# A change to a kernel

A Trainium2 kernel in Tile for eight cores. Each change is traced through the code before it is run; then its result is given, and at the end why.

## The inputs

From the reference program:

~~~python
kernel_name = 'mk_conv_seq_d2_conv_nchw96_r2_13c71b'
~~~

The reference program's inputs, by name, type and shape, before any split over the cores:

~~~text
x: bfloat16 [16, 48, 32, 32]
L0_conv_fc1_w: bfloat16 [48, 48]
L0_conv_fc1_b: bfloat16 [48]
L0_conv_fc1_s: bfloat16 [48]
L0_conv_fc1_t: bfloat16 [48]
L0_conv_ew: bfloat16 [96, 96]
L0_conv_eb: bfloat16 [96]
L0_conv_es: bfloat16 [96]
L0_conv_et: bfloat16 [96]
L0_conv_fc2_w: bfloat16 [48, 96]
L0_conv_fc2_b: bfloat16 [48]
L0_conv_fc2_s: bfloat16 [48]
L0_conv_fc2_t: bfloat16 [48]
L1_conv_w_f: bfloat16 [192, 96, 3, 3]
L1_conv_b_f: bfloat16 [192]
L1_conv_w_b: bfloat16 [192, 96, 3, 3]
L1_conv_b_b: bfloat16 [192]
L1_conv_w_proj: bfloat16 [48, 96]
L1_conv_gamma: bfloat16 [48]
L1_conv_beta: bfloat16 [48]
~~~

## The kernel

This version passes the check below.

~~~python
from contextlib import ExitStack
import numpy as np
from concourse import mybir
import concourse.bass as bass
F32 = mybir.dt.float32
BF = mybir.dt.bfloat16
U32 = mybir.dt.uint32
U16 = mybir.dt.uint16
AF = mybir.ActivationFunctionType
OP = mybir.AluOpType
AX = mybir.AxisListType
def input_shard_spec():
    return {"x": (("core_a", "core_b", "hbm"), None, None, None)}
def _consts():
    p = np.arange(128)
    eye = np.eye(128, dtype=np.float32)
    off = {}
    cols = []
    n = 0
    def put(name, a):
        nonlocal n
        off[name] = (n, n + a.shape[1])
        cols.append(a.astype(np.float32))
        n += a.shape[1]
    put("I", eye)
    put("IH", 0.5 * eye)
    put("IQ", 0.25 * eye)
    i2 = (p[:, None] % 64 == np.arange(64)[None]).astype(np.float32)
    put("I2", i2)
    put("BO", np.where(eye > 0, -4096.0, -0.5 * (p[:, None] // 64 == p[None] // 64)))
    put("MK", np.repeat((p[:, None] % 8 == np.arange(8)[None]).astype(np.float32), 64, axis=1))
    sel = np.zeros((128, 8, 128), np.float32)
    for q in range(128):
        sel[q, (q % 64) // 8, (q // 64) * 64:(q // 64) * 64 + 64] = 1
    nA = n
    put("SEL", sel.reshape(128, 1024))
    r = np.zeros((128, 2, 128), np.float32)
    r[np.arange(48), 0, np.arange(48)] = 1
    r[np.arange(48), 1, 64 + np.arange(48)] = 1
    put("R", r.reshape(128, 256))
    cb = np.concatenate(cols, 1)
    import ml_dtypes
    cb = cb.astype(ml_dtypes.bfloat16)
    cmb = ((p[:, None] % 64 == p[None] % 64) & (p[:, None] % 64 < 48)) / 16.0
    cf = np.concatenate([eye, (p % 64)[:, None], cmb], 1).astype(np.float32)
    return cb, off, cf, nA
def kernel(tc, ins, outs):
    nc = tc.nc
    out = outs[0][:, :, :, :]
    pe, act, dve, pool, sp = nc.tensor, nc.scalar, nc.vector, nc.gpsimd, nc.sync
    ET = mybir.EngineType
    cbn, off, cfn, nA = _consts()
    cbd = nc.inline_tensor(cbn, "kcb")
    cfd = nc.inline_tensor(cfn, "kcf")
    idd = [nc.dram_tensor("idx_scratch%d" % i, (2, 4096), BF) for i in range(2)]
    ins = {k: v[tuple(slice(None) for _ in v.shape)] for k, v in ins.items()}
    x = ins["x"]
    with tc.tile_pool(name="c", bufs=1) as cp, tc.tile_pool(name="w", bufs=2) as wp, \
            tc.tile_pool(name="za", bufs=2, space=bass.MemoryType.PSUM) as zap, \
            tc.tile_pool(name="zb", bufs=2, space=bass.MemoryType.PSUM) as zbp, \
            tc.tile_pool(name="pw", bufs=1, space=bass.MemoryType.PSUM) as pw_pool, \
            tc.tile_pool(name="ps", bufs=3, space=bass.MemoryType.PSUM) as pp, \
            tc.manual_schedule(engines={ET.PE, ET.Activation, ET.DVE, ET.Pool, ET.SP}):
        def ps(name):
            return pp.tile([128, 512], F32, name=name, tag="w")
        def psa(name):
            return zap.tile([128, 512], F32, name=name, tag="za")
        def psb(name):
            return zbp.tile([128, 512], F32, name=name, tag="zb")
        act.preload_act_table_set("sqrt_and_others")
        dm = cp.tile([128, 512], BF, name="dm")
        dve.memset(dm[:], 0.0)
        x2 = cp.tile([96, 2, 32, 32], BF, name="x2")
        xs = x.rearrange("b c h w -> c b (h w)")
        act.dma_start(out=x2[0:48].rearrange("c b h w -> c b (h w)"), in_=xs)
        act.dma_start(out=x2[48:96].rearrange("c b h w -> c b (h w)"), in_=xs)
        cb = cp.tile([128, cbn.shape[1]], BF, name="cb")
        fw = cp.tile([48, 48], BF, name="fw")
        cf = cp.tile([128, cfn.shape[1]], F32, name="cf")
        prm = {}
        def pcol(name, key, rows, n, q=sp):
            t_ = cp.tile([128, 1], BF, name="prm_" + name)
            prm[name] = t_
            if len(rows) == 2:
                dve.memset(t_[:], 0.0)
            for r0 in rows:
                q.dma_start(out=t_[r0:r0 + n], in_=ins[key].unsqueeze(1))
        x1 = cp.tile([128, 32, 2, 34], BF, name="x1")
        hs = cp.tile([128, 32, 2, 34], BF, name="hs")
        WX = cp.tile([128, 3, 4, 128], BF, name="WX")
        WH = cp.tile([128, 3, 4, 128], BF, name="WH")
        BA = cp.tile([128, 2, 8, 2, 96], BF, name="BA")
        WcT = cp.tile([98, 2, 96], BF, name="WcT")
        xw = cp.tile([98, 2, 8, 2, 64], BF, name="xw")
        F = cp.tile([96, 2, 128], BF, name="F")
        PJ = cp.tile([128, 2, 128], BF, name="PJ")
        xn = cp.tile([128, 2, 8, 48], F32, name="xn")
        ysb = cp.tile([128, 4, 2, 4, 32], BF, name="ysb")
        xg = cp.tile([128, 4, 2, 4, 32], BF, name="xg")
        ally = cp.tile([128, 8, 4, 256], BF, name="ally")
        allx = cp.tile([128, 8, 1024], BF, name="allx")
        alls = cp.tile([128, 8, 2], F32, name="alls")
        wpj = cp.tile([48, 128], BF, name="wpj")
        snd = cp.tile([128, 2], F32, name="snd")
        mh = cp.tile([128, 1], F32, name="mh")
        sp.dma_start(out=fw[:], in_=ins["L0_conv_fc1_w"])
        pcol("fs", "L0_conv_fc1_s", (0,), 48)
        pcol("fb", "L0_conv_fc1_b", (0,), 48, pool)
        pcol("ft", "L0_conv_fc1_t", (0,), 48, pool)
        sp.dma_start(out=cb[:, 0:576], in_=cbd[:, 0:576])
        ewt = cp.tile([96, 96], BF, name="ewt")
        sp.dma_start(out=ewt[:], in_=ins["L0_conv_ew"])
        pcol("es", "L0_conv_es", (0,), 96)
        pcol("eb", "L0_conv_eb", (0,), 96)
        pcol("et", "L0_conv_et", (0,), 96)
        wraw = cp.tile([128, 4 * 864], BF, name="wraw")
        for d, k in enumerate(("L1_conv_w_f", "L1_conv_w_b")):
            src = ins[k].rearrange("(g o) i a b -> o g (i a b)", g=4)
            dst = wraw[:].rearrange("p (g f) -> p g f", g=4)
            sp.dma_start(out=dst[64 * d:64 * d + 48], in_=src)
        sp.dma_start(out=cf[:], in_=cfd[:])
        sp.dma_start(out=cb[:, 576:nA], in_=cbd[:, 576:nA])
        sp.dma_start(out=cb[:, nA:], in_=cbd[:, nA:])
        f2w = cp.tile([48, 96], BF, name="f2w")
        sp.dma_start(out=f2w[:], in_=ins["L0_conv_fc2_w"])
        pcol("s2", "L0_conv_fc2_s", (0, 64), 48)
        pcol("b2", "L0_conv_fc2_b", (0, 64), 48)
        pcol("t2", "L0_conv_fc2_t", (0, 64), 48)
        dve.memset(wpj[:], 0.0)
        sp.dma_start(out=wpj[:].rearrange("o (d c) -> o d c", d=2)[:, :, 0:48],
                     in_=ins["L1_conv_w_proj"].rearrange("o (d c) -> o d c", d=2))
        pcol("ga", "L1_conv_gamma", (0, 64), 48)
        pcol("be", "L1_conv_beta", (0, 64), 48)
        def C(name, rows=slice(None)):
            a, b = off[name]
            return cb[rows, a:b]
        def P(name, n=128):
            return prm[name][0:n]
        I = C("I")
        IF = cf[:, 0:128]
        jcol = cf[:, 128:129]
        CMB = cf[:, 129:257]
        warm = pw_pool.tile([128, 512], F32, name="warm")
        def dummy(k=1, n=208):
            for _ in range(k):
                pe.matmul(warm[:, 0:n], lhsT=dm[:, 0:128], rhs=dm[:, 0:n], start=True, stop=True)
        whl = cp.tile([96, 3, 98], BF, name="whl")
        Ts = [None] * 33
        Ts[0] = wp.tile([112, 4, 64], F32, name="T", bufs=3)
        dve.memset(whl[:, 1, 96:98], 0.0)
        dve.memset(Ts[0][:, 3], 0.0)
        AS = [cp.tile([112, 64], F32, name="AS%d" % c) for c in range(2)]
        for c in range(2):
            dve.memset(AS[c][:], 0.0)
        dve.memset(snd[:], 0.0)
        dve.memset(mh[:], 1e-5)
        pool.memset(xw[96:98].rearrange("p a b c d -> p (a b c d)").bitcast(U32), 0x3F803F80)
        pool.memset(F[:].rearrange("p a b -> p (a b)").bitcast(U32), 0)
        pool.memset(PJ[:].rearrange("p a b -> p (a b)").bitcast(U32), 0)
        pool.memset(WX[:].rearrange("p a b c -> p (a b c)").bitcast(U32), 0)
        pool.memset(WH[:].rearrange("p a b c -> p (a b c)").bitcast(U32), 0)
        def pads(t_):
            v_ = t_[:].rearrange("p s b w -> p (s b) w")
            pool.memset(v_[0:128, :, 0:34:33], 0.0)
        dummy(k=22)
        x2v = x2[:].rearrange("c b (wr r) (wc k) -> c b wr r wc k", wr=4, wc=4)
        WR = [(0, 3), (1, 2)]
        def xwcopy(hf, w, fn):
            for b in range(2):
                o_ = xw[0:96, hf, 4 * b:4 * b + 4, w, :].rearrange("p q (r k) -> p r q k", r=8)
                fn(o_, x2v[:, b, WR[hf][w]])
        xwcopy(0, 0, dve.tensor_copy)
        xwcopy(0, 1, act.copy)
        xwcopy(1, 0, pool.tensor_copy)
        xwcopy(1, 1, pool.tensor_copy)
        pls = {}
        def lstm_mm(i, al):
            xh, kw = divmod(i, 3)
            pl = al("pl")
            for g in range(4):
                o0 = g * 864 + xh * 432
                sc = ("IH" if g != 2 else "I") if xh == 0 else ("IQ" if g != 2 else "IH")
                for d in range(2):
                    r = slice(64 * d, 64 * d + 48)
                    src = wraw[r, o0:o0 + 432].rearrange("p (i k) -> p i k", k=9)[:, :, 3 + kw]
                    pe.matmul(pl[r, g * 48:g * 48 + 48], lhsT=src, rhs=C(sc)[r, 64 * d:64 * d + 48], start=True, stop=True)
            pls[i] = pl
        def lstm_ev(i, ds=(0, 1), cp_=None):
            cp_ = cp_ or act.copy
            xh, kw = divmod(i, 3)
            Wd = (WX, WH)[xh]
            plv = pls[i][:, 0:192].rearrange("p (g o) -> p g o", g=4)
            if 0 in ds:
                cp_(Wd[0:48, kw, :, 0:48], plv[0:48])
            if 1 in ds:
                cp_(Wd[64:112, kw, :, 64:112], plv[64:112])
        weffb = cp.tile([48, 49], F32, name="weffb")
        dve.tensor_scalar(weffb[:, 0:48], fw[:], P("fs", 48), None, OP.mult)
        dve.tensor_scalar(weffb[:, 48:49], P("fb", 48), P("fs", 48), P("ft", 48), OP.mult, OP.add)
        whm = cp.tile([48, 98], BF, name="whm")
        dve.tensor_copy(whm[:, 0:48], weffb[:, 0:48])
        dve.tensor_copy(whm[:, 96:97], weffb[:, 48:49])
        dve.tensor_tensor(whm[:, 48:96], weffb[:, 0:48], whm[:, 0:48], OP.subtract)
        dve.tensor_tensor(whm[:, 97:98], weffb[:, 48:49], whm[:, 96:97], OP.subtract)
        pw = ps("pw")
        pe.matmul(pw[0:98, 0:48], lhsT=whm[:], rhs=I[0:48, 0:48], start=True, stop=True)
        W1T = cp.tile([98, 48], BF, name="W1T")
        act.copy(W1T[:], pw[0:98, 0:48])
        for d, k in enumerate(("L1_conv_b_f", "L1_conv_b_b")):
            bsrc = ins[k].rearrange("(u g o) -> u g o", u=1, g=4)
            sp.dma_start(out=WX[48:49, 1, :, 64 * d:64 * d + 48], in_=bsrc)
            sp.dma_start(out=WX[49:50, 1, 2, 64 * d:64 * d + 48], in_=bsrc[:, 2])
        def pair_ap(hf, p, k=98):
            return xw[0:k, hf, p].rearrange("p w n -> p (w n)")
        ss = cp.tile([128, 2, 8], F32, name="ss")
        mx = cp.tile([128, 2, 8], F32, name="mx")
        rn = cp.tile([128, 2, 8], F32, name="rn")
        sqv = cp.tile([128, 2, 8], F32, name="sqv")
        nods, sqs, Dqs, xnTs, Gs = [], [], [], [], [[], []]
        for hf in range(2):
            nd = ps("nd")
            ndv = nd[:, 0:384].rearrange("p (q c) -> p q c", q=8)
            for p in range(8):
                pe.matmul(ndv[:, p], lhsT=pair_ap(hf, p), rhs=W1T[:], start=(p == 0), stop=True, skip_group_check=True)
            nods.append(ndv)
        for hf in range(2):
            sq = wp.tile([128, 384], F32, name="sq")
            act.activation(sq[:], nods[hf], AF.Square)
            sqs.append(sq)
        def norms(hf):
            dve.tensor_reduce(ss[:, hf], sqs[hf][:].rearrange("p (q c) -> p q c", q=8), AX.X, OP.add)
            dve.tensor_scalar(mx[:, hf], ss[:, hf], 1e-24, None, OP.max)
            dve.tensor_scalar(sqv[:, hf], ss[:, hf], 1e24, 1.0, OP.mult, OP.min)
            act.activation(mx[:, hf], mx[:, hf], AF.Sqrt)
            dve.tensor_scalar(sqv[:, hf], sqv[:, hf], 1.0 / 64, None, OP.add)
            Dq = wp.tile([128, 8, 64], BF, name="Dq")
            pool.tensor_tensor(Dq[:], C("I2").unsqueeze(1).to_broadcast([128, 8, 64]),
                               sqv[:, hf].unsqueeze(2).to_broadcast([128, 8, 64]), OP.mult)
            Dqs.append(Dq)
        def normalize(hf):
            dve.reciprocal(rn[:, hf], mx[:, hf])
            for j in range(2):
                q = slice(4 * j, 4 * j + 4)
                dve.tensor_tensor(xn[:, hf, q], nods[hf][:, q], rn[:, hf, q].unsqueeze(2).to_broadcast([128, 4, 48]), OP.mult)
        def transp(hf, js=(0, 1)):
            if len(xnTs) <= hf:
                xnTs.append([[wp.tile([128, 4, 64], F32, name="xnT%d%d" % (j, w)) for w in range(2)] for j in range(2)])
            xnT = xnTs[hf]
            for j in js:
                pts = [(psa, psb)[j]("pt") for w in range(2)]
                for p in range(4):
                    for w in range(2):
                        r = slice(64 * w, 64 * w + 64)
                        ptv = pts[w][:, 0:256].rearrange("p (q n) -> p q n", q=4)
                        pe.matmul(ptv[64 * w:64 * w + 48, p], lhsT=xn[r, hf, 4 * j + p, :], rhs=IF[r, r], start=True, stop=True)
                for w in range(2):
                    r = slice(64 * w, 64 * w + 48)
                    (act.copy if w == 0 or hf == 1 else dve.tensor_copy)(
                        xnT[j][w][r], pts[w][r, 0:256].rearrange("p (q n) -> p q n", q=4))
        def gram_dq(hf, j):
            G = (psb if hf == 1 else ps)("G")
            Gv = G[:, 0:256].rearrange("p (q m) -> p q m", q=4)
            pe.matmul(Gv, lhsT=C("BO"), rhs=Dqs[hf][:, 4 * j:4 * j + 4], start=True, stop=False, skip_group_check=True)
            Gs[hf].append(Gv)
        def gram(hf, j):
            for p in range(4):
                for w in range(2):
                    a = xnTs[hf][j][w][64 * w:64 * w + 48, p]
                    pe.matmul(Gs[hf][j][64 * w:64 * w + 64, p], lhsT=a, rhs=a, start=False, stop=True, skip_group_check=True)
        esb = cp.tile([96, 1], F32, name="esb")
        pe1 = psa("pe1")
        eT = cp.tile([48, 3, 96], F32, name="eT")
        wc = cp.tile([96, 3, 49], F32, name="wc")
        bA = cp.tile([96, 1], F32, name="bA")
        for j in range(2):
            pe.matmul(pe1[0:48, j * 96:j * 96 + 96], lhsT=ewt[:, 48 * j:48 * j + 48], rhs=I[0:96, 0:96], start=True, stop=True)
        esf = cp.tile([96, 1], F32, name="esf")
        pool.tensor_copy(esf[:], P("es", 96))
        pool.tensor_scalar(esb[:], P("eb", 96), P("es", 96), P("et", 96), OP.mult, OP.add)
        act.copy(eT[:, 2], pe1[0:48, 0:96])
        act.copy(eT[:, 1], pe1[0:48, 96:192])
        norms(0)
        dve.tensor_tensor(eT[:, 0], eT[:, 2], eT[:, 1], OP.subtract)
        dummy(k=13)
        lstm_mm(0, psb)
        lstm_ev(0)
        normalize(0)
        pe2 = ps("pe2")
        for j in range(3):
            pe.matmul(pe2[0:96, 49 * j:49 * j + 49], lhsT=eT[:, j], rhs=weffb[:], start=True, stop=True)
        act.activation(wc[:].rearrange("p a b -> p (a b)"), pe2[0:96, 0:147], AF.Identity, scale=esf[:])
        norms(1)
        transp(0, (0,))
        transp(0, (1,))
        normalize(1)
        gram_dq(0, 0)
        gram_dq(0, 1)
        dummy(k=3)
        gram(0, 0)
        gram(0, 1)
        act.preload_act_table_set("gelu_and_others")
        pool.tensor_copy(whl[:, :, 0:48], wc[:, :, 0:48])
        pool.tensor_tensor(whl[:, :, 48:96], wc[:, :, 0:48], whl[:, :, 0:48], OP.subtract)
        pool.tensor_tensor(bA[:], wc[:, 2, 48:49], esb[:], OP.add)
        for j in (0,):
            pool.tensor_copy(whl[:, j, 96:97], bA[:])
            pool.tensor_tensor(whl[:, j, 97:98], bA[:], whl[:, j, 96:97], OP.subtract)
        pool.memset(x1[32:64].rearrange("p a b c -> p (a b c)").bitcast(U32), 0x3F003F00)
        pads(x1)
        ibs, v8s, i8s = [], [], []
        OH1 = cp.tile([128, 8, 512], BF, name="OH1")
        idxB = cp.tile([128, 2, 8, 512], BF, name="idxB")
        Ds = [None, None]
        idxTs = [None, None]
        for hf in range(2):
            v8s.append(cp.tile([128, 8, 8], F32, name="v8_%d" % hf))
            i8s.append(cp.tile([128, 8, 8], U32, name="i8_%d" % hf))
        def topk(hf, p, lag=1):
            if p < 8:
                dve.max(v8s[hf][:, p], Gs[hf][p // 4][:, p % 4])
            if p >= lag:
                dve.max_index(i8s[hf][:, p - lag], v8s[hf][:, p - lag], Gs[hf][(p - lag) // 4][:, (p - lag) % 4])
        ibt, pit = {}, {}
        def idx_ib(hf):
            ibt[hf] = wp.tile([128, 64], BF, name="ib")
            dve.tensor_copy(ibt[hf][:], i8s[hf][:].rearrange("p a b -> p (a b)"))
        def idx_pi(hf):
            pit[hf] = psa("pi")
            for w in range(2):
                r = slice(64 * w, 64 * w + 64)
                pe.matmul(pit[hf][r, 0:64], lhsT=ibt[hf][r, :], rhs=I[r, r], start=True, stop=True)
        def idx_ev(hf):
            idxT = wp.tile([128, 64], BF, name="idxT")
            (dve.tensor_copy if hf == 0 else act.copy)(idxT[:], pit[hf][:, 0:64])
            sp.dma_start(out=idd[hf][:, :].rearrange("w (q n) -> (w q) n", n=64), in_=idxT[:])
            idxTs[hf] = idxT
        def idx_bcast(hf, p0, p1):
            for w in range(2):
                srcd = idd[hf][w:w + 1, 512 * p0:512 * p1].to_broadcast([64, 512 * (p1 - p0)])
                sp.dma_start(out=idxB[64 * w:64 * w + 64, hf, p0:p1].rearrange("p a b -> p (a b)"), in_=srcd)
        def make_D(hf):
            D = wp.tile([128, 8, 64], BF, name="D")
            dve.tensor_tensor(D[:], idxTs[hf][:].unsqueeze(1).to_broadcast([128, 8, 64]),
                              C("MK").rearrange("p (a b) -> p a b", a=8), OP.mult)
            Ds[hf] = D
        pf = [None]
        def fc2_weights():
            f2s = cp.tile([48, 96], BF, name="f2s")
            pool.tensor_scalar(f2s[:], f2w[:], P("s2", 48), None, OP.mult)
            pf = psa("pf")
            pe.matmul(pf[0:96, 0:48], lhsT=f2s[:], rhs=I[0:48, 0:48], start=True, stop=True)
            act.copy(F[:, 0, 0:48], pf[0:96, 0:48])
            act.copy(F[:, 1, 64:112], pf[0:96, 0:48])
        be2 = cp.tile([112, 1], F32, name="be2")
        def proj_weights():
            pj = ps("pj")
            pe.matmul(pj[:, 0:48], lhsT=wpj[:], rhs=C("IH")[0:48, 0:48], start=True, stop=True)
            act.copy(PJ[0:48, 0, 0:48], pj[0:48, 0:48])
            act.copy(PJ[64:112, 0, 64:112], pj[64:112, 0:48])
            dve.tensor_copy(PJ[0:48, 1, 64:112], pj[0:48, 0:48])
            dve.tensor_copy(PJ[64:112, 1, 0:48], pj[64:112, 0:48])
        for p in range(10):
            topk(0, p, 2)
        pads(hs)
        pool.memset(ysb[96:128].rearrange("p a b c d -> p (a b c d)").bitcast(U32), 0)
        transp(1, (0,))
        transp(1, (1,))
        pe3 = psa("pe3")
        for j in range(2):
            pe.matmul(pe3[0:98, 96 * j:96 * j + 96], lhsT=whl[:, j], rhs=I[0:96, 0:96], start=True, stop=True)
        act.copy(WcT[:], pe3[0:98, 0:192].rearrange("p (a b) -> p a b", a=2))
        lstm_mm(1, psa)
        lstm_ev(1)
        gram_dq(1, 0)
        gram(1, 0)
        def half_ops(hf, modes):
            ops = []
            st = {}
            def add(eng, cost, fn, *a):
                ops.append((eng, cost, fn, a))
            hm = wp.tile([96, 8, 2, 64], BF, name="hm")
            hmT = wp.tile([128, 8, 96], BF, name="hmT")
            bts = {}
            def bt_mm(q, al=None):
                pb = (al or psa)("pbt")
                for p in range(2):
                    pe.matmul(pb[:, p * 192:p * 192 + 192], lhsT=pair_ap(hf, 2 * q + p), rhs=WcT[:].rearrange("p a b -> p (a b)"), start=True, stop=True)
                bts[q] = pb
            def bt_ev(q, eng=None):
                (eng or act.copy)(BA[:, hf, 2 * q:2 * q + 2].rearrange("p a c b -> p (a c b)"), bts[q][:, 0:384])
            def oh_mm(p):
                pb = (psa, ps)[hf]("pbc")
                pe.matmul(pb[:], lhsT=C("SEL")[:, 128 * p:128 * p + 128], rhs=Ds[hf][:].rearrange("p a b -> p (a b)"), start=True, stop=True)
                st["pbc", p] = pb
            def oh_ev(p):
                if modes[p] == "P":
                    OH = wp.tile([128, 512], BF, name="OH", bufs=4)
                    dve.tensor_scalar(OH[:], st["pbc", p][:], jcol, None, OP.is_equal)
                elif modes[p] == "S":
                    OH = wp.tile([128, 512], BF, name="OH", bufs=4)
                    dve.tensor_scalar(OH[:], idxB[:, hf, p], jcol, None, OP.is_equal)
                else:
                    OH = OH1[:, p]
                    pool.tensor_scalar(OH, idxB[:, hf, p], jcol, None, OP.is_equal)
                st["OH", p] = OH
            def pgv(p, h):
                if ("pg", p, h) not in st:
                    ns = 5 - h
                    st["pg", p, h] = ps("pg")[:, 0:96 * ns].rearrange("p (s o) -> p s o", s=ns)
                return st["pg", p, h]
            def a_mm(p, h):
                o_ = pgv(p, h)
                for w in range(2):
                    r = slice(64 * w, 64 * w + 64)
                    pe.matmul(o_[r], lhsT=C("I2")[r], rhs=BA[r, hf, p, 0].unsqueeze(1).to_broadcast([64, 5 - h, 96]),
                              start=(h == 0), stop=True, skip_group_check=True)
            def g_mm(p, h):
                o_ = pgv(p, h)
                for k in range(5 - h):
                    for w in range(2):
                        r = slice(64 * w, 64 * w + 64)
                        kk = 4 * h + k
                        lhs = C("I2")[r] if k == 4 else st["OH", p][r, 64 * kk:64 * kk + 64]
                        pe.matmul(o_[r, k], lhsT=lhs, rhs=BA[r, hf, p, 1], start=(h == 1 and k == 0), stop=True, skip_group_check=True)
            def pair_mm(p):
                a_mm(p, 0)
                g_mm(p, 0)
                g_mm(p, 1)
                a_mm(p, 1)
            def gelu(p, h):
                if p % 2 == 0 and h == 0:
                    st["gl", p // 2] = wp.tile([128, 2, 9, 96], BF, name="gl", bufs=3)
                act.activation(st["gl", p // 2][:, p % 2, (0, 5)[h]:(5, 9)[h]], st["pg", p, h], AF.Gelu)
            def tree(p0, n, lvl):
                gl = st["gl", p0 // 2][:, p0 % 2:p0 % 2 + n]
                o_ = hmT[:, p0:p0 + n]
                if lvl == 0:
                    t1 = st["t1"] = wp.tile([128, n, 4, 96], BF, name="t1_%d" % n)
                    dve.tensor_tensor(t1[:], gl[:, :, 0:4], gl[:, :, 5:9], OP.max)
                elif lvl == 1:
                    t1 = st["t1"]
                    t2 = st["t2"] = wp.tile([128, n, 2, 96], BF, name="t2_%d" % n)
                    dve.tensor_tensor(t2[:], t1[:, :, 0:2], t1[:, :, 2:4], OP.max)
                elif lvl == 2:
                    t2 = st["t2"]
                    dve.tensor_tensor(o_, t2[:, :, 0], t2[:, :, 1], OP.max)
                else:
                    dve.tensor_tensor(o_, o_, gl[:, :, 4], OP.max)
            def tree1(p, step):
                gl = st["gl", p // 2][:, p % 2]
                o_ = hmT[:, p]
                if step == "a1":
                    a1 = st["a1"] = wp.tile([128, 2, 96], BF, name="a1")
                    dve.tensor_tensor(a1[:], gl[:, 0:2], gl[:, 2:4], OP.max)
                elif step == "a2":
                    a2 = st["a2"] = wp.tile([128, 96], BF, name="a2")
                    dve.tensor_tensor(a2[:], st["a1"][:, 0], st["a1"][:, 1], OP.max)
                elif step == "a3":
                    dve.tensor_tensor(o_, st["a2"][:], gl[:, 4], OP.max)
                elif step == "b1":
                    b1 = st["b1"] = wp.tile([128, 2, 96], BF, name="b1")
                    dve.tensor_tensor(b1[:], gl[:, 5:7], gl[:, 7:9], OP.max)
                elif step == "b2":
                    b2 = st["b2"] = wp.tile([128, 96], BF, name="b2")
                    dve.tensor_tensor(b2[:], st["b1"][:, 0], st["b1"][:, 1], OP.max)
                else:
                    dve.tensor_tensor(o_, o_, st["b2"][:], OP.max)
            def hm_mm(b, p0=0, p1=4):
                st["hp", b, p0] = hp = psb("hp")
                for p in range(p0, p1):
                    pe.matmul(hp[0:96, 128 * p:128 * p + 128], lhsT=hmT[:, 4 * b + p], rhs=I, start=(p == p0), stop=True, skip_group_check=True)
            def hm_ev(b, p0=0, p1=4, eng=None):
                (eng or act.copy)(hm[:, 4 * b + p0:4 * b + p1], st["hp", b, p0][0:96, 128 * p0:128 * p1].rearrange("p (a w n) -> p a w n", a=p1 - p0, w=2))
            def po_ap(sw, k, b, p0=0, p1=4):
                if ("po", sw, k) not in st:
                    st["po", sw, k] = ps("po")
                return st["po", sw, k][:, 256 * b + 64 * p0:256 * b + 64 * p1].rearrange("p (q n) -> p q n", q=p1 - p0)
            def fc2_r(sw, k, b):
                pe.matmul(po_ap(sw, k, b), lhsT=C("R")[0:96, 128 * k:128 * k + 128],
                          rhs=xw[0:96, hf, 4 * b:4 * b + 4, k ^ sw], start=(b == 0), stop=False, skip_group_check=True)
            def fc2_f(sw, k, b, p0=0, p1=4):
                pe.matmul(po_ap(sw, k, b, p0, p1), lhsT=F[:, k], rhs=hm[:, 4 * b + p0:4 * b + p1, k ^ sw],
                          start=False, stop=True, skip_group_check=True)
            def fc2(sw, b, kk=None):
                for k in (range(2) if kk is None else (kk,)):
                    fc2_r(sw, k, b)
                    fc2_f(sw, k, b)
            def fc2_ev(sw, k, b, h=None, src=None, on_act=None):
                wr = WR[hf][k ^ sw]
                rows = slice(64 * k, 64 * k + 48)
                src = (st["po", sw, k][:, 256 * b:256 * b + 256] if src is None else src)[rows].rearrange("p (q r k) -> p r q k", q=4, r=8)
                if k == 0:
                    dst = x1[rows, 8 * wr:8 * wr + 8, b, 1:33]
                else:
                    s0 = 31 - 8 * wr
                    dst = x1[rows, s0 - 7:s0 + 1, b, 1:33]
                    src = src[:, ::-1]
                dst = dst.rearrange("p r (q k) -> p r q k", q=4)
                if h is not None:
                    dst, src = dst[:, 4 * h:4 * h + 4], src[:, 4 * h:4 * h + 4]
                if k == 0 if on_act is None else on_act:
                    act.activation(dst, src, AF.Identity, bias=be2[rows])
                else:
                    dve.tensor_scalar(dst, src, be2[rows], None, OP.add)
            return locals()
        def run(ops):
            for eng, cost, fn, a in ops:
                fn(*a)
        H0 = half_ops(0, "PPPPSSSS")
        H1 = half_ops(1, "SSSSSSSS")
        H = H0
        idx_ib(0)
        idx_pi(0)
        gram_dq(1, 1)
        gram(1, 1)
        H["bt_mm"](0, ps)
        H["bt_ev"](0)
        idx_ev(0)
        idx_bcast(0, 4, 8)
        make_D(0)
        H["oh_mm"](0)
        H["oh_mm"](1)
        topk(1, 0, 2)
        topk(1, 1, 2)
        topk(1, 2, 2)
        H["oh_ev"](0)
        H["a_mm"](0, 0)
        lstm_mm(2, ps)
        lstm_ev(2)
        H["oh_ev"](1)
        topk(1, 3, 2)
        topk(1, 4, 2)
        topk(1, 5, 2)
        for p in range(8):
            H["g_mm"](p, 0)
            H["gelu"](p, 0)
            H["g_mm"](p, 1)
            H["a_mm"](p, 1)
            H["gelu"](p, 1)
            if p + 1 < 8:
                H["a_mm"](p + 1, 0)
            if p in (2, 4, 6):
                H["tree"](p - 2, 2, 1)
            if p == 0:
                H["oh_mm"](2)
            if p < 3:
                H["bt_mm"](p + 1)
                H["bt_ev"](p + 1)
            if p in (5, 6):
                H1["bt_mm"](p - 5)
                H1["bt_ev"](p - 5)
            if p == 1:
                H["oh_mm"](3)
            if p + 2 < 8 and p != 2:
                H["oh_ev"](p + 2)
            if p == 1:
                topk(1, 6, 2)
                topk(1, 7, 2)
                H["oh_ev"](4)
                topk(1, 8, 2)
                topk(1, 9, 2)
                idx_ib(1)
            if p == 3:
                idx_pi(1)
                idx_ev(1)
                idx_bcast(1, 0, 2)
                idx_bcast(1, 2, 8)
            if p == 4:
                lstm_mm(3, psb)
                lstm_ev(3)
            if p in (2, 4, 6):
                H["tree"](p - 2, 2, 2)
                H["tree"](p - 2, 2, 3)
            if p in (1, 3, 5):
                H["tree"](p - 1, 2, 0)
            if p == 4:
                fc2_weights()
                pool.tensor_scalar(be2[:], P("b2", 112), P("s2", 112), P("t2", 112), OP.mult, OP.add)
            if p == 6:
                for l in range(4):
                    H["tree"](p, 1, l)
                H["hm_mm"](0)
                H["hm_ev"](0)
            if p == 7:
                for l in ("a1", "a2", "b1", "a3", "b2", "c"):
                    H["tree1"](p, l)
                H1["oh_ev"](0)
                dummy(k=4)
                H["hm_mm"](1, 0, 3)
                H["hm_ev"](1, 0, 3)
                for k in range(2):
                    H["fc2_r"](0, k, 0)
                    H["fc2_f"](0, k, 0)
                    H["fc2_r"](0, k, 1)
        lstm_mm(4, psb)
        H["hm_mm"](1, 3, 4)
        H["fc2_ev"](0, 0, 0)
        H["hm_ev"](1, 3, 4)
        H["fc2_ev"](0, 1, 0)
        H1["a_mm"](0, 0)
        H["fc2_f"](0, 0, 1)
        H["fc2_f"](0, 1, 1)
        H1["g_mm"](0, 0)
        H["fc2_ev"](0, 0, 1, 0)
        H["fc2_ev"](0, 1, 1, 0)
        H1["oh_ev"](1)
        lstm_ev(4, (0, 1), dve.tensor_copy)
        peq = [[] for _ in range(40)]
        slB = [[] for _ in range(40)]
        slA = [[] for _ in range(40)]
        slO = [[] for _ in range(40)]
        late = [[] for _ in range(40)]
        def H1f(name, *a):
            return lambda: H1[name](*a)
        slU = [[] for _ in range(40)]
        pos = {}
        def fmm(Hh, b, sw, k, p0=0, p1=4):
            o_ = pos[sw, b][:, 256 * k + 64 * p0:256 * k + 64 * p1].rearrange("p (q n) -> p q n", q=p1 - p0)
            pe.matmul(o_, lhsT=F[:, k], rhs=Hh["hm"][:, 4 * b + p0:4 * b + p1, k ^ sw], start=False, stop=True, skip_group_check=True)
        def rmm(Hh, b, sw, k):
            if k == 0:
                pos[sw, b] = ps("po")
            o_ = pos[sw, b][:, 256 * k:256 * k + 256].rearrange("p (q n) -> p q n", q=4)
            pe.matmul(o_, lhsT=C("R")[0:96, 128 * k:128 * k + 128], rhs=xw[0:96, Hh["hf"], 4 * b:4 * b + 4, k ^ sw],
                      start=(k == 0), stop=False, skip_group_check=True)
        def fev(Hh, b, sw, k, h=None, on_act=None):
            Hh["fc2_ev"](sw, k, b, h, pos[sw, b][:, 256 * k:256 * k + 256], on_act)
        for t in range(7):
            p = t + 1
            if t == 5:
                peq[t] += [H1f("hm_mm", 0)]
            if t + 2 < 8:
                peq[t] += [H1f("pair_mm", t + 2)]
            if t == 0:
                slB[t] += [H1f("oh_ev", 2)]
                slA[t] += [H1f("gelu", 0, 1), H1f("gelu", 1, 0), H1f("gelu", 1, 1)]
            else:
                slO[t] += [H1f("gelu", p, 0)]
                slA[t] += [H1f("gelu", p, 1)]
            if t + 3 < 8:
                slB[t] += [H1f("oh_ev", t + 3)]
            if p in (1, 3, 5):
                slA[t] += [H1f("tree", p - 1, 2, 0), H1f("tree", p - 1, 2, 1)]
                slA[t + 1] += [H1f("tree", p - 1, 2, 2), H1f("tree", p - 1, 2, 3)]
        for q in (2, 3):
            peq[q - 1].append(H1f("bt_mm", q, psb))
            slA[q - 1].append(H1f("bt_ev", q))
        slA[5] += [H1f("hm_ev", 0), H1f("tree", 6, 1, 0), H1f("tree", 6, 1, 1)]
        slU[6] += [H1f("tree", 6, 1, 2)]
        slB[6] += [H1f("hm_ev", 1, 0, 2, dve.tensor_copy)]
        slA[6] += [lambda: fev(H1, 0, 0, 0), H1f("tree", 6, 1, 3)] + [H1f("tree1", 7, l) for l in ("a1", "a2", "b1", "a3", "b2", "c")]
        slB[7] += [lambda: fev(H1, 0, 0, 1, None, True)]
        for k in range(2):
            peq[6] += [lambda k=k: rmm(H1, 0, 0, k), lambda k=k: fmm(H1, 0, 0, k)]
        peq[6] += [H1f("hm_mm", 1, 0, 2)]
        for k in range(2):
            peq[6] += [lambda k=k: rmm(H1, 1, 0, k)]
        peq[6] += [lambda: dummy(k=3)]
        def step7_pe():
            for k in range(2):
                fmm(H1, 1, 0, k, 0, 2)
            dummy(k=3)
        peq[7] += [step7_pe]
        st6 = cp.tile([112, 4, 6], F32, name="st6")
        yp = None
        yq = warm[:, 256:512]
        BW = "p (b w) -> p b w"
        GORD = "figo"
        GW = {"i": 0, "f": 1, "g": 2, "o": 3}
        za = {}
        zb = {}
        def xpart(u, part):
            if part == 0:
                za[u] = zap.tile([128, 2, 3, 64], F32, name="za", tag="za")
            elif u % 4 == 0:
                zb[u // 4] = zbp.tile([128, 8, 64], F32, name="zb", tag="zb")
            for gi in ((0, 1), (2, 3))[part]:
                if gi < 3:
                    o_ = za[u][:, :, gi]
                    st_ = gi == 0
                else:
                    o_ = zb[u // 4][:, 2 * (u % 4):2 * (u % 4) + 2]
                    st_ = u % 4 == 0
                for kw in (1, 0, 2):
                    pe.matmul(o_.rearrange("p s (b w) -> p s b w", b=2), lhsT=WX[0:112, kw, GW[GORD[gi]]],
                              rhs=x1[0:112, 2 * u:2 * u + 2, :, kw:kw + 32], start=(kw == 1 and st_), stop=False, skip_group_check=True)
        def proj(t):
            nonlocal yp
            s = t - 16
            if s % 4 == 0:
                yp = ps("yp")
            ymm(yp[:, 64 * (s % 4):64 * (s % 4) + 64], t)
        def ymm(dst, t):
            yv = dst.rearrange("p (b w) -> p b w", b=2)
            pe.matmul(yv, lhsT=PJ[0:112, 0], rhs=hs[0:112, t, :, 1:33], start=True, stop=False, skip_group_check=True)
            pe.matmul(yv, lhsT=PJ[0:112, 1], rhs=hs[0:112, 31 - t, :, 1:33], start=False, stop=True, skip_group_check=True)
        def yevac(c, d, y_=None):
            src = (yp if y_ is None else y_)[:, 0:256].rearrange("p (s b w) -> p b s w", s=4, b=2)
            if d == 0:
                act.copy(ysb[0:64, c], src[0:64])
            else:
                act.copy(ysb[64:112, c], src[64:112, :, ::-1])
        def ybn(c, bn=None):
            dve.bn_stats(st6[:, c], ysb[0:112, c].rearrange("p b s w -> p (b s w)") if bn is None else bn[0:112, 0:256])
        ccx = ExitStack()
        cc = None
        def ysend(c):
            cc.remote_dma_broadcast_einops(ally[0:64, :, c], ysb[0:64, c].rearrange("p b s w -> p (b s w)"), remote_sem=cc.sems[c], repeat="R p f -> S p R f")
            cc.remote_dma_broadcast_einops(ally[64:128, :, 3 - c], ysb[64:128, c].rearrange("p b s w -> p (b s w)"), remote_sem=cc.sems[c], repeat="R p f -> S p R f")
        TS = 8
        fb_, ig_, ob_ = {}, {}, {}
        BS = [cp.tile([112, 64], F32, name="BS%d" % c) for c in range(2)]
        CS = [[cp.tile([112, 64], F32, name="CS%d%d" % (c, k)) for k in range(2)] for c in range(2)]
        def banks(c):
            fb_[c] = (psa, ps)[c]("zF")
            ig_[c] = (psa, ps)[c]("zI")
            ob_[c] = psb("zO")
        def gates(c):
            return (fb_[c][:, 0:32], True), (ig_[c][:, 0:32], True), (ig_[c][:, 32:64], False), (ob_[c][:, 0:32], True)
        def xpart2(c, t, gs=(0, 1, 2, 3)):
            for gi, (o_, st_) in enumerate(gates(c)):
                if gi not in gs:
                    continue
                for kw in (1, 0, 2):
                    pe.matmul(o_, lhsT=WX[0:112, kw, GW["figo"[gi]]], rhs=x1[0:112, t, c, kw:kw + 32],
                              start=(kw == 1 and st_), stop=False, skip_group_check=True)
        def hpart(c, t):
            for gi, (o_, st_) in enumerate(gates(c)):
                for kw in range(3):
                    pe.matmul(o_, lhsT=WH[0:112, kw, GW["figo"[gi]]], rhs=hs[0:112, t - 1, c, kw:kw + 32],
                              start=False, stop=(kw == 2), skip_group_check=True)
        fts, ots, ths = {}, {}, {}
        def c_f(c, t):
            fts[c] = wp.tile([112, 32], F32, name="ft%d" % c)
            act.activation(fts[c][:], fb_[c][0:112, 0:32], AF.Sigmoid, scale=2.0)
        def c_i(c, t):
            act.activation(AS[c][:, 1:64:2], ig_[c][0:112, 0:32], AF.Sigmoid, scale=2.0)
        def c_go(c, t):
            ots[c] = wp.tile([112, 32], F32, name="ot%d" % c)
            act.activation(BS[c][:, 0:64:2], ig_[c][0:112, 32:64], AF.Tanh)
            act.activation(ots[c][:], ob_[c][0:112, 0:32], AF.Sigmoid, scale=2.0)
        def c_gates(c, t):
            c_f(c, t)
            c_i(c, t)
            c_go(c, t)
        def c_u(c, t):
            if t == TS:
                dve.scalar_tensor_tensor(BS[c][:, 1:64:2], Ts[TS][:, 3, 32 * c:32 * c + 32], 0.5, fts[c][:], OP.mult, OP.mult)
            else:
                dve.tensor_tensor(BS[c][:, 1:64:2], CS[c][(t - 1) % 2][:, 1:64:2], fts[c][:], OP.mult)
        def c_c(c, t):
            dve.tensor_tensor_scan(CS[c][t % 2][:], AS[c][:], BS[c][:], 0.0, OP.mult, OP.add)
        def c_th(c, t):
            ths[c] = wp.tile([112, 32], F32, name="th%d" % c)
            act.activation(ths[c][:], CS[c][t % 2][:, 1:64:2], AF.Tanh)
        def c_hs(c, t):
            dve.scalar_tensor_tensor(hs[0:112, t, c, 1:33], ots[c][:], 2.0, ths[c][:], OP.mult, OP.mult)
        def send_x():
            nonlocal cc
            pool.memset(xg[32:64].rearrange("p c b s w -> p (c b s w)").bitcast(U32), 0)
            pool.memset(xg[96:128].rearrange("p c b s w -> p (c b s w)").bitcast(U32), 0)
            for b in range(2):
                pool.tensor_copy(xg[0:48, :, b], x1[0:48, 16:32, b, 1:33].rearrange("p (c s) w -> p c s w", c=4))
                pool.tensor_copy(xg[64:112, :, b], x1[64:112, 31:15:-1, b, 1:33].rearrange("p (c s) w -> p c s w", c=4))
            cc = ccx.enter_context(tc.collective(replica_groups=[list(range(8))], shared_outs=[ally[:], allx[:], alls[:]], sems=6))
            cc.remote_dma_broadcast_einops(allx[:], xg[:].rearrange("p c b s w -> p (c b s w)"), remote_sem=cc.sems[5], repeat="R p f -> S p R f")
        xpart(0, 0)
        xpart(0, 1)
        H["fc2_ev"](0, 0, 1, 1)
        H["fc2_ev"](0, 1, 1, 1)
        H1["gelu"](0, 0)
        H1["oh_ev"](2)
        lstm_mm(5, psb)
        H1["g_mm"](0, 1)
        H1["a_mm"](0, 1)
        H1["a_mm"](1, 0)
        H1["g_mm"](1, 0)
        H1["g_mm"](1, 1)
        H1["a_mm"](1, 1)
        for t in range(TS):
            z = za[t // 2][:, t % 2]
            zo = zb[t // 8][:, t % 8]
            if t > 0:
                for gi in range(4):
                    for kw in range(3):
                        pe.matmul((z[:, gi] if gi < 3 else zo).rearrange(BW, b=2), lhsT=WH[0:112, kw, GW[GORD[gi]]], rhs=hs[0:112, t - 1, :, kw:kw + 32],
                                  start=False, stop=(kw == 2), skip_group_check=True)
            u = t // 2 + 1
            if u < 4:
                xpart(u, t % 2)
            for f in peq[t]:
                f()
            T = Ts[t]
            og = wp.tile([112, 64], F32, name="og")
            act.activation(T[:, 0:3], z[0:112], AF.Tanh)
            if t == 0:
                act.activation(og[:], zo[0:112], AF.Tanh)
                lstm_ev(5)
            for f in slO[t]:
                f()
            if t > 0:
                act.activation(og[:], zo[0:112], AF.Tanh)
            uv = wp.tile([112, 2, 64], F32, name="uv")
            dve.scalar_tensor_tensor(uv[:], T[:, 0:2], 1.0, T[:, 3:1:-1], OP.add, OP.mult)
            for f in slU[t]:
                f()
            Ts[t + 1] = wp.tile([112, 4, 64], F32, name="T", bufs=3)
            dve.scalar_tensor_tensor(Ts[t + 1][:, 3], uv[:, 0], 0.5, uv[:, 1], OP.mult, OP.add)
            for f in slB[t]:
                f()
            th = wp.tile([112, 64], F32, name="th")
            act.activation(th[:], Ts[t + 1][:, 3], AF.Tanh, scale=0.5)
            dve.scalar_tensor_tensor(hs[0:112, t, :, 1:33], og[:].rearrange(BW, b=2), 1.0, th[:].rearrange(BW, b=2), OP.add, OP.mult)
            for f in slA[t]:
                f()
        H1["hm_mm"](1, 2, 4)
        banks(0)
        xpart2(0, TS)
        H1["hm_ev"](1, 2, 4)
        act.preload_act_table_set("sigmoid_and_others")
        dummy(k=3)
        for k in range(2):
            fmm(H1, 1, 0, k, 2, 4)
        fa = [[] for _ in range(40)]
        fb = [[] for _ in range(40)]
        fp = [[] for _ in range(40)]
        fd = [[] for _ in range(40)]
        def late_mm(Hh, b, k):
            rmm(Hh, b, 1, k)
            fmm(Hh, b, 1, k)
        def late_ev(Hh, b, k, h):
            fev(Hh, b, 1, k, h)
        for j, (Hh, b) in enumerate(((H1, 0), (H1, 1), (H0, 0), (H0, 1))):
            t0 = 9 + 3 * j
            fp[t0] += [lambda Hh=Hh, b=b: late_mm(Hh, b, 0)]
            fp[t0 + 1] += [lambda Hh=Hh, b=b: late_mm(Hh, b, 1)]
            fd[t0 + 1] += [lambda Hh=Hh, b=b: late_ev(Hh, b, 1, None)]
            fa[t0 + 2] += [lambda Hh=Hh, b=b: late_ev(Hh, b, 0, None)]
        for c in range(3):
            t0 = 21 + 3 * c
            r0 = 16 + 4 * c
            fp[t0] += [lambda r=r0: proj(r), lambda r=r0 + 1: proj(r)]
            fp[t0 + 1] += [lambda r=r0 + 2: proj(r), lambda r=r0 + 3: proj(r)]
            fa[t0 + 2] += [lambda c=c: yevac(c, 0)]
            fd[t0 + 2] += [lambda c=c: yevac(c, 1)]
            fb[t0 + 2] += [lambda c=c: ysend(c)]
            fd[t0 + 3] += [lambda c=c: ybn(c)]
        fb[8] += [proj_weights]
        fb[21] += [send_x]
        for t in range(TS, 32):
            hpart(0, t)
            if t == TS:
                for h in range(2):
                    for k in (1, 0):
                        fev(H1, 1, 0, k, h, False)
                dummy(k=4)
                banks(1)
                xpart2(1, t, (0, 1, 2))
            xpart2(1, t, (3,))
            c_gates(0, t)
            c_u(0, t)
            for f in fp[t]:
                f()
            dummy(k=1)
            for f in fa[t]:
                f()
            hpart(1, t)
            c_c(0, t)
            if t < 31:
                xpart2(0, t + 1)
            c_f(1, t)
            c_i(1, t)
            c_u(1, t)
            c_th(0, t)
            c_hs(0, t)
            c_go(1, t)
            c_c(1, t)
            if t > 28:
                ymm(yq[:, 64 * (t - 29):64 * (t - 29) + 64], t - 1)
            dummy(k=1)
            if t < 31:
                xpart2(1, t + 1, (0, 1, 2))
            for f in fd[t]:
                f()
            c_th(1, t)
            c_hs(1, t)
            for f in fb[t]:
                f()
        ymm(yq[:, 192:256], 31)
        yevac(3, 0, yq)
        ybn(3, yq)
        yevac(3, 1, yq)
        act.preload_act_table_set("sqrt_and_others")
        mv = cp.tile([112, 2], F32, name="mv")
        dve.bn_aggr(mv[:], st6[:])
        dve.tensor_copy(snd[0:112, 0:1], mv[:, 0:1])
        dve.scalar_tensor_tensor(snd[0:112, 1:2], mv[:, 0:1], mv[:, 0:1], mv[:, 1:2], OP.mult, OP.add)
        cc.remote_dma_broadcast_einops(alls[:], snd[:], remote_sem=cc.sems[4], repeat="R p f -> S p R f")
        ysend(3)
        cc.wait_inc(cc.sems[5], 16, acquire=[allx[:]])
        cc.wait_inc(cc.sems[4], 16, acquire=[alls[:]])
        for c in range(4):
            cc.wait_inc(cc.sems[c], 32, acquire=[ally[0:64, :, c], ally[64:128, :, 3 - c]])
        ccx.close()
        ssum = cp.tile([128, 2], F32, name="ssum")
        dve.tensor_reduce(ssum[:], alls[:].rearrange("p r f -> p f r"), AX.X, OP.add)
        pst = ps("pst")
        pe.matmul(pst[:, 0:2], lhsT=CMB, rhs=ssum[:], start=True, stop=True)
        va = cp.tile([128, 4], F32, name="va")
        sb = cp.tile([128, 2], F32, name="sb")
        dve.tensor_scalar(va[:, 1:2], pst[:, 0:1], pst[:, 0:1], pst[:, 1:2], OP.mult, OP.subtract)
        dve.tensor_scalar(va[:, 3:4], pst[:, 0:1], -1.0, P("ga"), OP.mult, OP.mult)
        act.activation(va[:, 2:3], va[:, 1:2], AF.Sqrt, scale=-1.0, bias=mh[:])
        dve.reciprocal(va[:, 2:3], va[:, 2:3])
        dve.scalar_tensor_tensor(sb[:, 1:2], va[:, 3:4], va[:, 2:3], P("be"), OP.mult, OP.add)
        dve.tensor_tensor(sb[:, 0:1], va[:, 2:3], P("ga"), OP.mult)
        ov = out.rearrange("(r b) c h w -> c r b (h w)", r=8)
        yrs, frs, yts = {}, {}, {}
        def fin_act(r):
            yrs[r] = wp.tile([112, 1024], BF, name="yr", bufs=5)
            act.activation(yrs[r][:], ally[0:112, r].rearrange("p c f -> p (c f)"), AF.Relu, scale=sb[0:112, 0:1], bias=sb[0:112, 1:2])
        def fin_dve(r):
            yt = wp.tile([112, 1024], BF, name="yt", bufs=2)
            yrs[r] = wp.tile([112, 1024], BF, name="yrd", bufs=2)
            dve.tensor_scalar(yt[:], ally[0:112, r].rearrange("p c f -> p (c f)"), sb[0:112, 0:1], sb[0:112, 1:2], OP.mult, OP.add)
            yts[r] = yt
        def fin_relu(r):
            dve.tensor_scalar(yrs[r][:], yts[r][:], 0.0, None, OP.max)
        def fin_add(r, eng):
            fr = frs.get(r // 2)
            if fr is None:
                fr = frs[r // 2] = cp.tile([112, 2, 2, 16, 32], BF, name="fr%d" % (r // 2))
            eng.tensor_tensor(fr[:, r % 2].rearrange("p b (c s) w -> p c b (s w)", c=4), yrs[r][:].rearrange("p (c b f) -> p c b f", c=4, b=2),
                              allx[0:112, r].rearrange("p (c b f) -> p c b f", c=4, b=2), OP.add)
        def fin_out(r0, n, q=sp):
            src = frs[r0 // 2][:, r0 % 2:r0 % 2 + n]
            for d in range(2):
                dst = out[2 * r0:2 * r0 + 2 * n, :, 16 - 16 * d:32 - 16 * d, :].rearrange("b c h w -> c b (h w)")
                (sp, q)[d].dma_start(out=dst, in_=src[64 * d:64 * d + 48].rearrange("p r b s w -> p (r b) (s w)"))
        fin_act(1)
        fin_act(4)
        fin_dve(0)
        fin_relu(0)
        fin_add(0, dve)
        fin_out(0, 1, act)
        fin_act(3)
        fin_dve(2)
        fin_add(1, dve)
        fin_out(1, 1, act)
        fin_act(5)
        fin_add(4, pool)
        fin_relu(2)
        fin_dve(6)
        fin_add(2, dve)
        fin_out(2, 1, act)
        fin_act(7)
        fin_add(3, dve)
        fin_out(3, 1, act)
        fin_relu(6)
        fin_add(5, dve)
        fin_out(4, 2, act)
        fin_add(6, dve)
        fin_out(6, 1, act)
        fin_add(7, dve)
        fin_out(7, 1, act)
~~~

## The check

Each version is built for the chip and then run in the instruction-level simulator with its race detector on. The run must end, and the outputs must be finite and agree with the reference within bounds. A version can fail by a data race, a semaphore race, a deadlock, NaN or inf, wrong values, a read of memory that it has not written, or a refusal by the build. The simulator fills memory that was never written with NaN and refuses most reads of bytes that still belong to an earlier tile. Tile gives a tile its slot at its first write; tiles of one tag take their slots in the order in which the code first writes them, while other ready work may be reordered; a deadlock over slots is found when the kernel is built.

## Change 1, to the kernel above

~~~diff
--- before.py
+++ after.py
@@ -601,6 +601,7 @@
         H["fc2_f"](0, 0, 1)
         H["fc2_f"](0, 1, 1)
         H1["g_mm"](0, 0)
+        H1["bt_mm"](2)
         H["fc2_ev"](0, 0, 1, 0)
         H["fc2_ev"](0, 1, 1, 0)
         H1["oh_ev"](1)
@@ -625,40 +626,40 @@
                       start=(k == 0), stop=False, skip_group_check=True)
         def fev(Hh, b, sw, k, h=None, on_act=None):
             Hh["fc2_ev"](sw, k, b, h, pos[sw, b][:, 256 * k:256 * k + 256], on_act)
-        for t in range(7):
+        slA[0] += [H1f("oh_ev", 2), H1f("gelu", 0, 1), H1f("gelu", 1, 0), H1f("oh_ev", 3)]
+        slA[1] += [H1f("gelu", 1, 1)]
+        peq[1] += [H1f("g_mm", 1, 1), H1f("a_mm", 1, 1)]
+        for t in range(1, 7):
             p = t + 1
+            u, r = divmod(t, 2)
+            if t == 1:
+                peq[t] += [lambda: xpart(1, 0), lambda: xpart(1, 1)]
+            elif t < 6:
+                peq[t] += [lambda u=u, r=r: xpart(u + 1, r)]
             if t == 5:
                 peq[t] += [H1f("hm_mm", 0)]
-            if t + 2 < 8:
-                peq[t] += [H1f("pair_mm", t + 2)]
-            if t == 0:
-                slB[t] += [H1f("oh_ev", 2)]
-                slA[t] += [H1f("gelu", 0, 1), H1f("gelu", 1, 0), H1f("gelu", 1, 1)]
-            else:
-                slO[t] += [H1f("gelu", p, 0)]
-                slA[t] += [H1f("gelu", p, 1)]
-            if t + 3 < 8:
-                slB[t] += [H1f("oh_ev", t + 3)]
-            if p in (1, 3, 5):
-                slA[t] += [H1f("tree", p - 1, 2, 0), H1f("tree", p - 1, 2, 1)]
-                slA[t + 1] += [H1f("tree", p - 1, 2, 2), H1f("tree", p - 1, 2, 3)]
-        for q in (2, 3):
-            peq[q - 1].append(H1f("bt_mm", q, psb))
-            slA[q - 1].append(H1f("bt_ev", q))
-        slA[5] += [H1f("hm_ev", 0), H1f("tree", 6, 1, 0), H1f("tree", 6, 1, 1)]
-        slU[6] += [H1f("tree", 6, 1, 2)]
-        slB[6] += [H1f("hm_ev", 1, 0, 2, dve.tensor_copy)]
-        slA[6] += [lambda: fev(H1, 0, 0, 0), H1f("tree", 6, 1, 3)] + [H1f("tree1", 7, l) for l in ("a1", "a2", "b1", "a3", "b2", "c")]
-        slB[7] += [lambda: fev(H1, 0, 0, 1, None, True)]
+            peq[t] += [H1f("pair_mm", p)]
+            slA[t] += [H1f("gelu", p, 0), H1f("gelu", p, 1)]
+            if 2 <= t and t + 2 < 8:
+                slB[t] += [H1f("oh_ev", t + 2)]
+            if t in (1, 2, 4):
+                p0 = {1: 0, 2: 2, 4: 4}[t]
+                slA[t] += [H1f("tree", p0, 2, 0)]
+        for t, p0 in ((2, 0), (3, 2), (5, 4)):
+            slA[t] = [H1f("tree", p0, 2, l) for l in (1, 2, 3)] + slA[t]
+        peq[2].append(H1f("bt_mm", 3, psb))
+        slB[3].insert(0, H1f("bt_ev", 3))
+        slA[5] += [H1f("tree", 6, 1, 0), H1f("tree", 6, 1, 1)]
+        slB[6] += [H1f("hm_ev", 0), H1f("tree", 6, 1, 2)]
+        slA[6] = [H1f("tree", 6, 1, 3)] + slA[6] + [lambda: fev(H1, 0, 0, 0, None, False)] + [H1f("tree1", 7, l) for l in ("a1", "a2", "a3", "b1", "b2")]
+        slU[7] += [H1f("tree1", 7, "c")]
+        slB[7] += [lambda: fev(H1, 0, 0, 1, None, True), H1f("hm_ev", 1, 0, 2, dve.tensor_copy)]
         for k in range(2):
-            peq[6] += [lambda k=k: rmm(H1, 0, 0, k), lambda k=k: fmm(H1, 0, 0, k)]
-        peq[6] += [H1f("hm_mm", 1, 0, 2)]
+            slB[6] += [lambda k=k: rmm(H1, 0, 0, k), lambda k=k: fmm(H1, 0, 0, k)]
+        slB[6] += [H1f("hm_mm", 1, 0, 2)]
         for k in range(2):
-            peq[6] += [lambda k=k: rmm(H1, 1, 0, k)]
-        peq[6] += [lambda: dummy(k=3)]
+            slB[6] += [lambda k=k: rmm(H1, 1, 0, k)]
         def step7_pe():
-            for k in range(2):
-                fmm(H1, 1, 0, k, 0, 2)
             dummy(k=3)
         peq[7] += [step7_pe]
         st6 = cp.tile([112, 4, 6], F32, name="st6")
@@ -769,14 +770,12 @@
         H["fc2_ev"](0, 0, 1, 1)
         H["fc2_ev"](0, 1, 1, 1)
         H1["gelu"](0, 0)
-        H1["oh_ev"](2)
+        H1["bt_ev"](2)
         lstm_mm(5, psb)
         H1["g_mm"](0, 1)
         H1["a_mm"](0, 1)
         H1["a_mm"](1, 0)
         H1["g_mm"](1, 0)
-        H1["g_mm"](1, 1)
-        H1["a_mm"](1, 1)
         for t in range(TS):
             z = za[t // 2][:, t % 2]
             zo = zb[t // 8][:, t % 8]
@@ -785,9 +784,6 @@
                     for kw in range(3):
                         pe.matmul((z[:, gi] if gi < 3 else zo).rearrange(BW, b=2), lhsT=WH[0:112, kw, GW[GORD[gi]]], rhs=hs[0:112, t - 1, :, kw:kw + 32],
                                   start=False, stop=(kw == 2), skip_group_check=True)
-            u = t // 2 + 1
-            if u < 4:
-                xpart(u, t % 2)
             for f in peq[t]:
                 f()
             T = Ts[t]
@@ -795,7 +791,7 @@
             act.activation(T[:, 0:3], z[0:112], AF.Tanh)
             if t == 0:
                 act.activation(og[:], zo[0:112], AF.Tanh)
-                lstm_ev(5)
+                lstm_ev(5, (0,))
             for f in slO[t]:
                 f()
             if t > 0:
@@ -808,6 +804,8 @@
             dve.scalar_tensor_tensor(Ts[t + 1][:, 3], uv[:, 0], 0.5, uv[:, 1], OP.mult, OP.add)
             for f in slB[t]:
                 f()
+            if t == 0:
+                lstm_ev(5, (1,), dve.tensor_copy)
             th = wp.tile([112, 64], F32, name="th")
             act.activation(th[:], Ts[t + 1][:, 3], AF.Tanh, scale=0.5)
             dve.scalar_tensor_tensor(hs[0:112, t, :, 1:33], og[:].rearrange(BW, b=2), 1.0, th[:].rearrange(BW, b=2), OP.add, OP.mult)
@@ -820,7 +818,7 @@
         act.preload_act_table_set("sigmoid_and_others")
         dummy(k=3)
         for k in range(2):
-            fmm(H1, 1, 0, k, 2, 4)
+            fmm(H1, 1, 0, k)
         fa = [[] for _ in range(40)]
         fb = [[] for _ in range(40)]
         fp = [[] for _ in range(40)]
~~~

### Trace

1. Hunks in diff order.
   - Prologue: `H1["bt_mm"](2)` added after `H1["g_mm"](0, 0)`; default allocator `psa`, tag "za" (2 slots).
   - Slot lists rebuilt: `oh_ev`, `gelu`, `tree`, `pair_mm`, `bt_ev(3)`, `hm_ev(0)`, and the `rmm`/`fmm` of H1 move between or within `peq`, `slO`, `slA`, `slB`, `slU`. `xpart` enters `peq`. Tags "w" (3), "za" (2), "zb" (2), "OH" (4), "gl" (3).
   - `step7_pe` loses its two `fmm` calls.
   - Before the loop: `oh_ev(2)` replaced by `bt_ev(2)`; `g_mm(1,1)` and `a_mm(1,1)` removed.
   - In the loop: the direct `xpart(u, t % 2)` is removed; `lstm_ev(5)` is split between ACT (0:48) and DVE (64:112).
   - After the loop: `fmm(H1, 1, 0, k)` now covers all four pairs.

2. Tag "za". Earlier users (`pi`, `pf`, `pbt` of H1 q=0,1) are all evacuated by p=6. Then `pbt`(2) takes one slot and `za[0]` the other, at `xpart(0, 0)`. The next first write is `xpart(1, 0)` in `peq[1]`, which needs `pbt`(2) free; `H1["bt_ev"](2)` precedes the loop. At t=2, u=1, r=0 gives `xpart(2,0)`, needing `za[0]`; its last read is the Tanh of t=1. At t=4, `xpart(3,0)` needs `za[1]`, last read at t=3. `banks(0)` takes two after t=7, when `za[2]` and `za[3]` are done. No cycle.

3. Is every x part present before its recurrent part? u=1 is written whole at t=1 and used at t=2. u=2 is written at t=2 and t=3, used at t=4. u=3 is written at t=4 and t=5, used at t=6. `lambda u=u, r=r` binds values. Within a `za` bank, `st_ = gi == 0` clears bits once, with f first; the later gates overwrite clear bits. `zb[0]` is cleared only at u=0, and later u use other columns. By the Trainium skill's PSUM page, a matmul without `first_mm` overwrites where the bit is clear, so these sums hold. The x1 rows 0..7 come from H0's `fc2_ev(0, ...)` calls before the loop.

4. Tag "zb". `zb[0]` holds one slot through t=7. The other: `lstm_mm(5)` (both copies at t=0), then `pbt`(3) at `peq[2]` (`bt_ev` at `slB[3]`), then `hp`(0) at `peq[5]`, freed by `hm_ev(0)` at the head of `slB[6]`, then `hp`(1,0) later in `slB[6]`, freed in `slB[7]`. After the loop, `hm_mm(1,2,4)` and `zO` take the two free slots. `banks(1)` needs the former, and `hm_ev(1,2,4)` comes before it. Closed.

5. Tag "w", from the prologue: po0, po1, pg(0,0). `g_mm(0,1)` and `a_mm(1,0)` replace po0 and po1, whose last `fc2_ev` calls precede. At t=1, pg(1,1) needs pg(0,0), freed by `gelu(0,0)` before the loop; pg(2,0) and pg(2,1) need pg(0,1) and pg(1,0), freed in `slA[0]`. At t=2, pg(3,0) needs pg(1,1) and pg(3,1) needs pg(2,0), both freed in `slA[1]`. Trips 3 to 6 repeat: each pair needs tiles gelu'd one trip earlier or more.

6. At t=6: pg(7,0) and pg(7,1) are live when `slB[6]` runs. `rmm(H1,0,0,0)` takes the third slot. `rmm(H1,1,0,0)` then asks for pg(7,0)'s slot, whose reader `gelu(7,0)` stands later, in `slA[6]`. Does this deadlock? PE waits on ACT. Before that gelu, ACT has `hm_ev(0)` (needs t=5's `hm_mm`) and the `th` Tanh, which needs `Ts[7]` on DVE. DVE before that has `tree(6,1,2)` after `Ts[7]`, and nothing needing the blocked PE instruction. `gelu(7,0)` needs `pair_mm(7)`, issued earlier in `peq[6]`. ACT reaches it without PE, so the graph has no cycle. The order among "w" tiles also remains the code order.

7. OH lifetimes. `oh_ev(2)` and `(3)` in `slA[0]` feed `pair_mm(2)` and `(3)` at t=1, 2. `oh_ev(4..7)` sit in `slB[2..5]`, feeding `pair_mm(4..7)` at t=3..6. With four slots, OH4 needs OH0 (`g_mm(0,1)`, before the loop), and OH5 needs OH1, last read by `g_mm(1,1)` at t=1. The old second evaluation of `oh_ev(2)` simply disappears.

8. BA reads: pairs 4, 5 first at t=3 need q=2, evacuated before the loop. Pairs 6, 7 first at t=5 need q=3, evacuated in `slB[3]`. Both written before the reads.

9. pg accumulation for pair 1, half 1: `g_mm(1,1)` starts the bank with `h == 1 and k == 0`, once per 64-row half, and `a_mm(1,1)` adds after it. Row halves are separate quadrants. Order preserved.

10. Trees share `st["t1"]` and `st["t2"]`. `slA[1]`: gelu(1,1), gelu(2,*), tree(0) level 0. `slA[2]`: tree(0) levels 1 to 3, gelu(3,*), tree(2) level 0. `slA[3]`: tree(2) levels 1 to 3, gelu(4,*). `slA[4]`: gelu(5,*), tree(4) level 0. `slA[5]`: tree(4) levels 1 to 3, gelu(6,*), tree(6,1) levels 0, 1. `slB[6]` has level 2, and `slA[6]` begins with level 3. No key is overwritten before its read. For pair 7, gelu(7,*) precedes a1, a2, a3, b1, b2, and "c" in `slU[7]` follows a3. "gl" of pair 6 reuses pair 0's slot, finished in `slA[2]`.

11. `hm_mm(0)` at t=5 reads hmT 0..3, complete in `slA[3]`. `hm_mm(1,0,2)` in `slB[6]` reads hmT 4, 5, complete in `slA[5]`. `hm_mm(1,2,4)` after the loop reads 6 and 7, complete by `slU[7]`.

12. FC2: `fmm(H1,0,0,k)` follows `hm_ev(0)`. The full `fmm(H1,1,0,k)` follows both evacuations of b=1, so the removed partial products are covered once, not twice or zero times. `rmm` starts each bank with k=0 only, and the k=1 columns overwrite clear bits. `fev(H1, 0, 0, 0, None, False)` runs on DVE, PSUM fp32 to SBUF with a per-partition add, a legal form. Both b=0 evacuations precede `xpart2(0, TS)`; the b=1 ones precede `xpart2(1, t, ...)`.

13. `lstm_ev(5, (0,))` on ACT and `(1,)` on DVE read different quadrants of one tile, and Tile orders same-bank pairs anyway. They write disjoint WH rows with kw=2, both before the h matmuls of t=1 in code, so that read is tracked behind them.

14. No fault is established. The riskiest new access is the `rmm(H1, 1, 0, 0)` slot request ahead of `gelu(7,0)`; it closes because ACT reaches that gelu using only `pair_mm(7)` and earlier PE work. All moved producers still precede their readers and accumulation groups are intact. The forecast is that the change passes.

Verdict before the run: it passes the check (chance of passing: 88 in 100).

### Result

The version passed the check.

## Why change 1 passed

A near version read memory that it had not written, or went out of bounds:

~~~text
concourse.bass_interp.WorkerFailure: Worker process crashed during simulation: 1 (exit code 1), 2 (exit code 1), 3 (exit code 1), 4 (exit code 1), 5 (exit code 1), 6 (exit code 1), 7 (exit code 1), 8 (exit code 1)
Worker 1 raised RuntimeError: Attempt to read data for sbuf tensor hm_476 (id: 79) accessed memory that's uninitialized
(The other workers' errors are in this exception's `raised`, and on stderr.)
~~~

From that version to this one:

~~~diff
--- before.py
+++ after.py
@@ -656,8 +656,8 @@
         slB[7] += [lambda: fev(H1, 0, 0, 1, None, True), H1f("hm_ev", 1, 0, 2, dve.tensor_copy)]
         for k in range(2):
-            peq[6] += [lambda k=k: rmm(H1, 0, 0, k), lambda k=k: fmm(H1, 0, 0, k)]
-        peq[6] += [H1f("hm_mm", 1, 0, 2)]
+            slB[6] += [lambda k=k: rmm(H1, 0, 0, k), lambda k=k: fmm(H1, 0, 0, k)]
+        slB[6] += [H1f("hm_mm", 1, 0, 2)]
         for k in range(2):
-            peq[6] += [lambda k=k: rmm(H1, 1, 0, k)]
+            slB[6] += [lambda k=k: rmm(H1, 1, 0, k)]
         def step7_pe():
             dummy(k=3)
~~~

The tightest point is the first FC2 product of H1. `fmm(H1, 0, 0, k)` reads H1's `hm` at pairs 0 to 3, and that half's only writer is `hm_ev(0)`. The change moves that writer from `slA[5]` to `slB[6] += [H1f("hm_ev", 0), H1f("tree", 6, 1, 2)]`.

In trip 6 the loop runs `peq[6]` first and `slB[6]` after `Ts[7]` is written. The products therefore had to move too. They are appended to `slB[6]` after the line above, so `hm_ev(0)` comes earlier in the code and Tile makes the matmul wait for it.

The near version left `rmm` and `fmm` in `peq[6]`. There `fmm` reads `hm` before any write to it is traced, so nothing exists to wait for. The simulator reported `hm_476` as uninitialized. The message does not name the instruction. By the code, the only reads of an `hm` tile ahead of its write in that version are the two `fmm(H1, 0, 0, k)` in `peq[6]`, k=0 first. The rule, that memory never written may as a rule not be read, comes from the check and the message; the order comes from the code.

The same order covers b=1: the `fmm` calls of `step7_pe` are gone, and `fmm(H1, 1, 0, k)` stands after both `hm_ev(1, 0, 2, dve.tensor_copy)` in `slB[7]` and `H1["hm_ev"](1, 2, 4)`. No chip run is given (not run).

The trace in hindsight. The forecast was right. Step 12 decided it: "`fmm(H1,0,0,k)` follows `hm_ev(0)`", and the near version's run shows what happens without that order.

Step 14 is false in "The riskiest new access is the `rmm(H1, 1, 0, 0)` slot request ahead of `gelu(7,0)`". The kernel before the change already had that request in `peq[6]`, before `gelu(7,0)` in `slO[6]`, on the same three "w" slots, so it is not new. The new risk is the order of `hm_ev(0)` and `fmm`.

The pass bears out steps 2, 4, 5 and 6, which found no deadlock over slots.

To carry over. When a change defers an evacuation to a later list of an unrolled step, check that every matmul reading its tile is moved behind it in the order in which the loop runs those lists.
